# Filler TensorE transposes before the modulation matmuls and at the hand-over from attention to the expert phase

A Trainium2 kernel in raw Bass, reviewed for correctness before it was run.

## The reference

~~~python
import numpy as np
import jax
import jax.numpy as jnp
def _softmax(x, axis=-1):
    return jax.nn.softmax(x, axis=axis)
def _gelu(x):
    return jax.nn.gelu(x, approximate=True)
def _silu(x):
    return jax.nn.silu(x)
def _sigmoid(x):
    return jax.nn.sigmoid(x)
def _layernorm(x, axis=-1, eps=1e-05):
    m = jnp.mean(x, axis=axis, keepdims=True)
    v = jnp.var(x, axis=axis, keepdims=True)
    return (x - m) / jnp.sqrt(v + eps)
def _scatter_add(tgt, idx, src, axis=0):
    return tgt.at[idx].add(src)
def _segment_sum(src, seg, n):
    return jax.ops.segment_sum(src, seg, n)
kernel_name = 'mk_adaln_d1_jaxref_r4_191584'
def setup_inputs(seed: int=0):
    np.random.seed(seed)
    _w = jnp.asarray
    def _L0_attn_setup():
        import jax, jax.numpy as jnp
        import numpy as np
        D_MODEL = 256
        N_HEADS = 16
        D_HEAD = D_MODEL // N_HEADS
        EPS = 1e-06
        def _phi(x):
            return jax.nn.elu(x) + 1.0
        key = jax.random.key(seed)
        k1, k2, k3 = jax.random.split(key, 3)
        x = jax.random.normal(k1, (4, 1024, D_MODEL), dtype=jnp.float32)
        s = 1.0 / np.sqrt(D_MODEL)
        w_qkv = jax.random.uniform(k2, (3 * D_MODEL, D_MODEL), minval=-s, maxval=s, dtype=jnp.float32)
        w_out = jax.random.uniform(k3, (D_MODEL, D_MODEL), minval=-s, maxval=s, dtype=jnp.float32)
        return {'x': x, 'w_qkv': w_qkv, 'w_out': w_out}
    _L0_attn_in = _L0_attn_setup()
    def _L0_ffn_setup():
        import math
        import jax, jax.numpy as jnp
        import numpy as np
        D_MODEL = 256
        D_HIDDEN = 512
        N_EXPERTS = 8
        TOP_K = 2
        CAPACITY_FACTOR = 1.25
        def _moe_forward(x, w_router, w_gate, w_down):
            B, T, D = x.shape
            N = B * T
            xf = x.reshape(N, D)
            logits = xf.astype(jnp.float32) @ w_router.T
            gates = jax.nn.softmax(logits, axis=-1)
            topk_gates, topk_idx = jax.lax.top_k(gates, TOP_K)
            expert_mask = jax.nn.one_hot(topk_idx, N_EXPERTS, dtype=jnp.int32).sum(axis=1)
            capacity = math.ceil(N / N_EXPERTS * CAPACITY_FACTOR)
            position_in_expert = jnp.cumsum(expert_mask, axis=0) - 1
            expert_mask = expert_mask * (position_in_expert < capacity)
            keep = jnp.take_along_axis(expert_mask, topk_idx, axis=1) > 0
            topk_gates = topk_gates * keep
            topk_gates = topk_gates / (topk_gates.sum(axis=-1, keepdims=True) + 1e-06)
            hidden = jax.nn.silu(xf @ w_gate.T)
            combine = (topk_gates[:, :, None] * jax.nn.one_hot(topk_idx, N_EXPERTS, dtype=topk_gates.dtype)).sum(axis=1)
            y = jnp.zeros((N, D), dtype=x.dtype)
            for e in range(N_EXPERTS):
                y = y + combine[:, e:e + 1] * (hidden @ w_down[e].T)
            return y.reshape(B, T, D)
        key = jax.random.key(seed)
        k0, k1, k2, k3 = jax.random.split(key, 4)
        B, T = (2, 512)
        x = jax.random.normal(k0, (B, T, D_MODEL), dtype=jnp.float32)
        w_router = jax.random.normal(k1, (N_EXPERTS, D_MODEL), dtype=jnp.float32) * 0.02
        w_gate = jax.random.normal(k2, (D_HIDDEN, D_MODEL), dtype=jnp.float32) * 0.02
        w_down = jax.random.normal(k3, (N_EXPERTS, D_MODEL, D_HIDDEN), dtype=jnp.float32) * 0.02
        return {'x': x, 'w_router': w_router, 'w_gate': w_gate, 'w_down': w_down}
    _L0_ffn_in = _L0_ffn_setup()
    _L0_c = _w((lambda *s: np.random.randn(*s).astype(np.float32) * 0.05)(4, 256))
    _L0_wmod = _w((lambda *s: np.random.randn(*s).astype(np.float32) * 0.05)(256, 6 * 256) * 256 ** (-0.5))
    _d = {'L0_attn_x': _L0_attn_in['x'], 'L0_attn_w_qkv': _L0_attn_in['w_qkv'], 'L0_attn_w_out': _L0_attn_in['w_out'], 'L0_ffn_w_router': _L0_ffn_in['w_router'], 'L0_ffn_w_gate': _L0_ffn_in['w_gate'], 'L0_ffn_w_down': _L0_ffn_in['w_down'], 'L0_c': _L0_c, 'L0_wmod': _L0_wmod}
    _x0 = _d['L0_attn_x']
    _d['L0_attn_x'] = jax.random.normal(jax.random.fold_in(jax.random.key(seed), 1), (4, 2048, 256), dtype=_x0.dtype)
    del _x0
    return _d
def reference(L0_attn_x, L0_attn_w_qkv, L0_attn_w_out, L0_ffn_w_router, L0_ffn_w_gate, L0_ffn_w_down, L0_c, L0_wmod):
    def _L0_attn_ref(x, w_qkv, w_out):
        import jax, jax.numpy as jnp
        import numpy as np
        D_MODEL = 256
        N_HEADS = 16
        D_HEAD = D_MODEL // N_HEADS
        EPS = 1e-06
        def _phi(x):
            return jax.nn.elu(x) + 1.0
        B, L, D = x.shape
        H, dh = (N_HEADS, D_HEAD)
        qkv = jnp.einsum('bld,ed->ble', x, w_qkv)
        qkv = qkv.reshape(B, L, 3, H, dh).transpose(2, 0, 3, 1, 4)
        q, k, v = (_phi(qkv[0]), _phi(qkv[1]), qkv[2])
        qT = q.transpose(2, 0, 1, 3)
        kT = k.transpose(2, 0, 1, 3)
        vT = v.transpose(2, 0, 1, 3)
        S0 = jnp.zeros((B, H, dh, dh), dtype=x.dtype)
        z0 = jnp.zeros((B, H, dh), dtype=x.dtype)
        def step(carry, inp):
            S, z = carry
            q_t, k_t, v_t = inp
            S = S + k_t[..., :, None] * v_t[..., None, :]
            z = z + k_t
            num = jnp.einsum('bhde,bhd->bhe', S, q_t)
            den = jnp.maximum(jnp.sum(z * q_t, axis=-1, keepdims=True), EPS)
            return ((S, z), num / den)
        _, out = jax.lax.scan(step, (S0, z0), (qT, kT, vT))
        out = out.transpose(1, 0, 2, 3).reshape(B, L, D)
        return jnp.einsum('bld,ed->ble', out, w_out)
    def _L0_ffn_ref(x, w_router, w_gate, w_down):
        import math
        import jax, jax.numpy as jnp
        import numpy as np
        D_MODEL = 256
        D_HIDDEN = 512
        N_EXPERTS = 8
        TOP_K = 2
        CAPACITY_FACTOR = 1.25
        def _moe_forward(x, w_router, w_gate, w_down):
            B, T, D = x.shape
            N = B * T
            xf = x.reshape(N, D)
            logits = xf.astype(jnp.float32) @ w_router.T
            gates = jax.nn.softmax(logits, axis=-1)
            topk_gates, topk_idx = jax.lax.top_k(gates, TOP_K)
            expert_mask = jax.nn.one_hot(topk_idx, N_EXPERTS, dtype=jnp.int32).sum(axis=1)
            capacity = math.ceil(N / N_EXPERTS * CAPACITY_FACTOR)
            position_in_expert = jnp.cumsum(expert_mask, axis=0) - 1
            expert_mask = expert_mask * (position_in_expert < capacity)
            keep = jnp.take_along_axis(expert_mask, topk_idx, axis=1) > 0
            topk_gates = topk_gates * keep
            topk_gates = topk_gates / (topk_gates.sum(axis=-1, keepdims=True) + 1e-06)
            hidden = jax.nn.silu(xf @ w_gate.T)
            combine = (topk_gates[:, :, None] * jax.nn.one_hot(topk_idx, N_EXPERTS, dtype=topk_gates.dtype)).sum(axis=1)
            y = jnp.zeros((N, D), dtype=x.dtype)
            for e in range(N_EXPERTS):
                y = y + combine[:, e:e + 1] * (hidden @ w_down[e].T)
            return y.reshape(B, T, D)
        return _moe_forward(x, w_router, w_gate, w_down)
    x = L0_attn_x
    mod = (_silu(L0_c) @ L0_wmod).reshape(L0_c.shape[0], 6, 1, -1)
    sa, ca, ga, sb, cb, gb = (mod[:, 0], mod[:, 1], mod[:, 2], mod[:, 3], mod[:, 4], mod[:, 5])
    ga = (2 * (ga >= 0) - 1) * jnp.maximum(jnp.abs(ga), 0.25)
    gb = (2 * (gb >= 0) - 1) * jnp.maximum(jnp.abs(gb), 0.25)
    h = _layernorm(x, axis=-1) * (1 + ca) + sa
    x = x + ga * _L0_attn_ref(h, L0_attn_w_qkv, L0_attn_w_out)
    h = _layernorm(x, axis=-1) * (1 + cb) + sb
    x = x + gb * _L0_ffn_ref(h, L0_ffn_w_router, L0_ffn_w_gate, L0_ffn_w_down)
    return x
_drawn_inputs = setup_inputs
def setup_inputs(seed=0):
    import zlib
    import numpy as np
    out = dict(_drawn_inputs(seed))
    spreads = {}
    factors = {'L0_attn_w_qkv': 8.0,
     'L0_attn_w_out': 8.0,
     'L0_ffn_w_router': 5.86,
     'L0_ffn_w_gate': 5.214,
     'L0_ffn_w_down': 5.135,
     'L0_c': 4.64,
     'L0_wmod': 4.574}
    for name, (base, spread) in spreads.items():
        noise = np.random.default_rng([zlib.crc32(name.encode()), seed]).standard_normal(out[name].shape)
        drawn = base * np.exp(spread * noise) if base else spread * noise
        out[name] = jnp.asarray(drawn.astype(out[name].dtype))
    for name, factor in factors.items():
        out[name] = (out[name] * factor).astype(out[name].dtype)
    return out
~~~

## The kernel before

This version passed the check below.

Parts that the change does not touch are left out, as marked.

~~~python
from contextlib import ExitStack
import concourse.bass as bass
from concourse import mybir
F32 = mybir.dt.float32
BF16 = mybir.dt.bfloat16
F32R = mybir.dt.float32r
I32 = mybir.dt.int32
ALU = mybir.AluOpType
ACT = mybir.ActivationFunctionType
AX_X = mybir.AxisListType.X
P = 128
D = 256
DC = D // P
H = 16
DH = D // H
HC = H // DC
VW = 32
SW = DH + 1
SPLIT = ((0, 0), (0, 1), (1, 0))
BATCH = 4
SEQ = 2048
TOK = BATCH * SEQ
TILES = TOK // P
GT = 4
GROUPS = TILES // GT
GW = GT * P
TPB = SEQ // P
E = 8
F = 512
FC = F // P
CAP = 1280
SLOTS = E * CAP
ROW = D + 4 + D
BW = 256
BS = CAP // BW
BIG = 1.0e5
LN_EPS = 1e-5
DEN_EPS = 1e-6
NR = 28
def adaln_block(nc, x, wqkv, wo, wr, wg, wd, c, wmod, out, xe, mod_rows):
    with ExitStack() as ctx:
        def sb(name, shape, dt=F32):
            return ctx.enter_context(nc.sbuf_tensor(name, shape, dt))
        def ps(name):
            return ctx.enter_context(nc.psum_tensor(name, [P, 512], F32))
        def sem(name):
            return ctx.enter_context(nc.semaphore(name))
        X = sb("X", [P, TILES, D])
        QT = sb("QT", [P, 2, DC, GW])
        QM = sb("QM", [P, 2, 2, DC, P])
        KT = sb("KT", [P, 2, DC, GW])
        VA = sb("VA", [P, 2, GT, H, SW])
# ... lines 53 to 57 left out
        EX = sb("EX", [P, 2, GW])
# ... lines 59 to 73 left out
        MB = sb("MB", [P, BATCH, 3, D])
        ident = sb("ident", [P, P])
        tri = sb("tri", [P, 2, P])
        before = sb("before", [P, P], BF16)
# ... lines 78 to 122 left out
        with ExitStack() as attention:
            Sm = attention.enter_context(nc.sbuf_tensor("Sm", [P, 2, H, P], F32))
        QS = sb("QS", [P, 2, FC, BW], F32R)
        KS = sb("KS", [P, 2, DC, BW], F32R)
        VS = sb("VS", [P, 2, DC, BW], F32R)
# ... lines 128 to 146 left out
        WD = [[wq_flat[:, k * 1024:(k + 1) * 1024].rearrange("p (f n) -> p f n", f=FC) for k in range(2)],
# ... lines 148 to 150 left out
        XT = [a.rearrange("p (k c n) -> p k c n", k=2, c=DC)
# ... lines 152 to 155 left out
        PJ = [ps("PJ0"), ps("PJ1")]
        SCW = ctx.enter_context(nc.psum_tensor("SCW", [P, 4, 512], F32))
        SC = [SCW[:, k, :] for k in range(2)]
        KR, MA = SCW[:, 2, :], SCW[:, 3, :]
        OB = SCW[:, 0:2, 0:DC * P].rearrange("p b (c i) -> p b c i", c=DC)
        MD = ps("MD")
        SB = ps("SB")
# ... lines 163 to 172 left out
        fills = sem("fills")
        consts = sem("consts")
        wipe = sem("wipe")
        c_silu = sem("c_silu")
# ... lines 177 to 202 left out
        state_full = sem("state_full")
        sbd_done = sem("sbd_done")
        av_done = sem("av_done")
        ot_done = sem("ot_done")
# ... lines 207 to 239 left out
        rested = sem("rested")
        sent = [sem("sent0"), sem("sent1")]
        rows_in = [sem(f"rows_in{i}") for i in range(BS)]
        wd_in = [sem("wd_in0"), sem("wd_in1")]
# ... lines 244 to 257 left out
        N_CONST = 14
# ... lines 259 to 281 left out
        def _(sp):
# ... lines 283 to 304 left out
            def leave(i, k):
                g = i * 2 + k
                sp.wait_ge(x1_done, g * GT + GT)
                sp.dma_start(out[bass.ds(g * GW, GW), :].rearrange("(t p) d -> p t d", p=P),
                             X[:, bass.ds(g * GT, GT), :]).then_inc(stored, 16)
                at_least(sp, sent[k], i * 128)
                sp.dma_start(Hrow[:, k, :, D + 4:ROW],
                             mod_rows[bass.ds(i // 2, 1), 3 * D:4 * D].unsqueeze(1).to_broadcast([P, GT, D])
# ... lines 313 to 327 left out
            for k in range(2):
                sp.wait_ge(sent[k], 128 * (GROUPS // 2))
            sp.wait_ge(av_done, TILES)
            sp.wait_ge(route, NR * GROUPS)
            def load_rows(ep, s, n):
                S = ep * (2 * BS) + s
# ... lines 334 to 347 left out
        def _(pool):
            pool.memset(w_r[:], 0.0).then_inc(wr_zero, 1)
            pool.memset(erow[:], 0.0).then_inc(fills, 1)
            pool.memset(ident[:], 1.0).then_inc(fills, 1)
            pool.memset(tri[:], 1.0).then_inc(fills, 1)
            pool.memset(pairmask[:], 1.0).then_inc(fills, 1)
            pool.memset(before[:], 1.0).then_inc(fills, 1)
            pool.memset(ones[:], 1.0).then_inc(consts, 1)
            pool.memset(Sbd[:], 0.0).then_inc(consts, 1)
            pool.memset(mhalf[:], -0.5).then_inc(consts, 1)
            pool.memset(macc[0], 0.0).then_inc(consts, 1)
            pool.memset(e12[:], 1.0).then_inc(consts, 1)
            pool.iota(rev[:], [[-1, E]], base=E, channel_multiplier=0,
                      allow_small_or_imprecise_dtypes=True).then_inc(consts, 1)
            pool.iota(base[:], [[CAP, E]], base=0, channel_multiplier=0,
                      allow_small_or_imprecise_dtypes=True).then_inc(consts, 1)
            pool.iota(eid[:], [[1, E]], base=0, channel_multiplier=0,
                      allow_small_or_imprecise_dtypes=True).then_inc(consts, 1)
            pool.iota(carry[:], [[0, 4], [-1, 2]], base=1, channel_multiplier=0,
                      allow_small_or_imprecise_dtypes=True).then_inc(consts, 1)
            pool.wait_ge(fills, 5)
            pool.memset(erow[:, :, D + 2:D + 3], BIG).then_inc(consts, 1)
            pool.affine_select(out=ident[:], in_=ident[:], pattern=[[-1, P]], compare_op=ALU.is_equal, fill=0.0,
                               base=0, channel_multiplier=1).then_inc(consts, 1)
            pool.affine_select(out=tri[:], in_=tri[:], pattern=[[0, 2], [1, P]], compare_op=ALU.is_ge, fill=0.0,
                               base=0, channel_multiplier=-1).then_inc(consts, 1)
            pool.affine_select(out=before[:], in_=before[:], pattern=[[1, P]], compare_op=ALU.is_gt, fill=0.0,
                               base=0, channel_multiplier=-1).then_inc(consts, 1)
            pool.affine_select(out=pairmask[:], in_=pairmask[:], pattern=[[-2 * DH, GT]], compare_op=ALU.is_ge,
                               fill=0.0, base=0, channel_multiplier=1).then_inc(wipe, 1)
            pool.wait_ge(wipe, 1)
            pool.affine_select(out=pairmask[:], in_=pairmask[:], pattern=[[2 * DH, GT]], compare_op=ALU.is_ge,
                               fill=0.0, base=DH - 1, channel_multiplier=-1).then_inc(consts, 1)
            def breather(k):
                pool.tensor_tensor(idle[:, k:k + 1], mhalf[:, 0:1], mhalf[:, 0:1], ALU.add).then_inc(breath, 1)
            def slot_(it, j, n):
                T = it * 8 + j
                G = it * 2 + j // 4
# ... lines 386 to 402 left out
                def modulate():
# ... lines 404 to 407 left out
                    if gn >= 3 and q == 2:
                        pool.wait_ge(sent[hp], 128 * ((it - 1) if gp == 0 else it))
                    if q == 2:
                        number(gn - 1)
# ... lines 412 to 425 left out
                def send_row(t, k, par=1 - gp):
                    pool.indirect_dma_start(
                        xe, bass.IndirectOffsetOnAxis(sloti[:, par, k, t:t + 1], 0), Hrow[:, par, t, :], None,
                        bounds_check=SLOTS - 1, oob_is_err=False).then_inc(sent[par], 16)
                paced = tile_ok(n) and group_ok(gn - 3)
                if paced and q == 0:
# ... lines 432 to 434 left out
                if n == TILES - 1:
# ... lines 436 to 442 left out
                    send_row(1, 1, 1)
                    pool.wait_ge(sent[0], 128 * (GROUPS // 2 - 1))
                    number(GROUPS - 2)
                    pool.wait_ge(state_full, TILES)
# ... lines 447 to 455 left out
                if n == TILES:
# ... lines 457 to 464 left out
                    for t in range(1, GT):
                        for k in range(2):
                            send_row(t, k, 0)
                    pool.wait_ge(sent[1], 128 * (GROUPS // 2 - 1))
                    number(GROUPS - 1)
                    departure(GROUPS - 1)
# ... lines 471 to 478 left out
                if paced and q == 1:
                    pool.wait_ge(sc_full[1], 2 * T + 2)
                    send_row(1, 0)
                def deviations(rs, vp, nm, nb, s_vp, s_pow, s_rstd, count):
                    pool.wait_ge(s_vp, count)
                    pool.tensor_tensor(rs[:], vp[:], mhalf[:], ALU.pow).then_inc(s_pow, 1)
                    pool.wait_ge(s_pow, count)
                    pool.tensor_tensor(nb[:], nm[:], rs[:], ALU.mult).then_inc(s_rstd, 1)
                if q == 1 and gn == GROUPS - 1:
# ... lines 488 to 511 left out
                if q == 2 and group_ok(gn - 1) and gn < GROUPS - 1:
                    modulate()
            pool.wait_ge(consts, N_CONST)
            run_slots(slot_)
            def down_lo(ep, k):
                pool.wait_ge(wd_hi, ep * 2 + k + 1)
                pool.tensor_tensor(WD[k][1], WD_raw[k], WD[k][0].bitcast(F32), ALU.subtract).then_inc(wd_lo, 1)
            def give_back(ep, s, n):
                S = ep * (2 * BS) + s
# ... lines 521 to 544 left out
        def _(act):
# ... lines 546 to 552 left out
            def early(j):
# ... lines 554 to 564 left out
                if j == 11:
                    act.wait_ge(consts, N_CONST)
                    act.dma_start(xe[:, 0:D + 4].rearrange("(p n) r -> p n r", p=P),
                                  erow[:].to_broadcast([P, SLOTS // P, D + 4])).then_inc(init_out, 16)
            def stage1_transposed(it, G, cidx, bcol):
                N = G + 1
# ... lines 571 to 574 left out
            def stage1_hi(G, cidx):
                N = G + 1
                act.wait_ge(h_raw, 2 * N + cidx + 1)
                act.activation(hT[:, 0, cidx, :], hT_raw[:, cidx, :], ACT.Copy).then_inc(h_hi, 1)
            def stage1_qk(G, m, npar, n_next):
                N = G + 1
# ... lines 581 to 607 left out
            def rows_kept(g, half):
                late = g - GROUPS + 2
                act.wait_ge(sent[g % 2], 128 * (GROUPS // 2 - 1))
                act.wait_ge(back_full, 2 * late + half + 1)
                act.activation(Hrow[:, g % 2, 2 * half:2 * half + 2, 0:D],
                               PJ[half * late][:].rearrange("p (t d) -> p t d", t=2), ACT.Copy).then_inc(rows_out, 1)
            def weights(g):
# ... lines 615 to 617 left out
                if g >= 2:
                    act.wait_ge(sent[g % 2], 128 * (g // 2))
                act.activation(Hrow[:, g % 2, :, D + 3:D + 4], rk[:, 0, :].unsqueeze(2), ACT.Copy,
                               scale=-1.0, bias=float(E)).then_inc(gexp, 1)
# ... lines 622 to 637 left out
            def ln1_norm(G, gl):
                L = G + 2
# ... lines 640 to 656 left out
            def stage1_v(G, u, npar, n_next):
                N = G + 1
# ... lines 659 to 664 left out
            def slot_(it, j, n):
                T = it * 8 + j
                G = it * 2 + j // 4
# ... lines 668 to 745 left out
            def hidden(ep, s, n):
                S = ep * (2 * BS) + s
# ... lines 748 to 757 left out
            def slots_hi(ep, s, n):
                S = ep * (2 * BS) + s
# ... lines 760 to 789 left out
        def _(dve):
            dve.memset(VA[:], 1.0).then_inc(dve_setup, 1)
            def early(j):
                if j == 0:
                    dve.wait_ge(consts, N_CONST)
                    dve.tensor_reduce(parity[:, 0:1], pairmask[:], AX_X, ALU.add).then_inc(gate_fix, 1)
                    dve.wait_ge(gate_fix, 1)
# ... lines 797 to 835 left out
            def normalise_heads(T, first, second):
                on = MD[:].rearrange("p (h w) -> p h w", h=H)
                dve.wait_ge(on_full, T)
                dve.tensor_scalar(den[:].unsqueeze(2), on[:, :, DH:DH + 1], DEN_EPS, None, ALU.max).then_inc(den_done, 1)
# ... lines 840 to 847 left out
            def state(it, T, j):
# ... lines 849 to 852 left out
                dve.scalar_tensor_tensor(Sbd[:].rearrange("p c s w -> p (c s) w")[:, :, 0:SW],
                                         SB[:, 0:DC * 2 * SW].rearrange("p (h w) -> p h w", h=DC * 2),
                                         keep_it, headmask[:], ALU.mult, ALU.mult).then_inc(sbd_done, 1)
            def phi(G, m, npar):
                N = G + 1
                dst = (QT if m < 2 else KT)[:, npar, m % 2, :]
                dve.wait_ge(pj_read, 6 * N + m + 1)
                dve.scalar_tensor_tensor(dst, dst, 1.0, EX[:, m % 2, :], ALU.add, ALU.min).then_inc(phi_done, 1)
            def ln_tail(st, mv, vp, nm, s_ag, s_vp, count):
                for t in range(GT):
                    dve.bn_aggr(mv[:, t, :], st[:, t, :]).then_inc(s_ag, 1)
                dve.wait_ge(s_ag, 4 * count)
                dve.tensor_scalar(nm[:].unsqueeze(2), mv[:, :, 0:1], -1.0, None, ALU.mult)
                dve.tensor_scalar(vp[:].unsqueeze(2), mv[:, :, 1:2], LN_EPS, None, ALU.add).then_inc(s_vp, 1)
            def ln1_stats(it, G, gp):
                L = G + 2
# ... lines 869 to 914 left out
            def place(g, k):
# ... lines 916 to 939 left out
                elif k == 4:
                    if g >= 2:
                        dve.wait_ge(sent[pg], 128 * (g // 2))
                    done(dve.tensor_copy(sloti[:, pg], slot[:]))
                    done(dve.scalar_tensor_tensor(gk[:], slot[:], BIG / 2, gk[:], ALU.is_lt, ALU.mult))
# ... lines 945 to 954 left out
            def add_out(T):
                xt = X[:, bass.ds(T - 1, 1), :].rearrange("p a d -> p (a d)")
                dve.wait_ge(op_full, T)
                at_least(dve, x1_done, T - 1)
                dve.tensor_tensor(xt, xt, MD[:, 0:D], ALU.add).then_inc(x1_done, 1)
            def row_stats(tile, t):
                dve.bn_stats(st2[:, t, :], X[:, bass.ds(tile, 1), :].rearrange("p a d -> p (a d)")).then_inc(bn2, 1)
# ... lines 962 to 983 left out
            def slot_(it, j, n):
                T = it * 8 + j
                G = it * 2 + j // 4
# ... lines 987 to 1041 left out
                    ln_tail(st2, mv2, vp2, nm2, ag2, vpe2, GROUPS - 1)
                if n == TILES - 1:
                    dve.wait_ge(x1_done, n)
                    row_stats(n - 1, 2)
                    last_deviations(0, GT - 1, 1, between)
                if q == 1 and group_ok(gn - 1) and gn != GROUPS:
                    dve.wait_ge(bn2, 4 * G)
                if q == 0 and group_ok(gn + 2) and gn < 1:
                    ln1_stats(it, G, gp)
                if q == 1 and group_ok(gn + 2):
                    dve.wait_ge(bn1, 4 * (G + 3))
                while small[0] < 13:
                    between()
                if n == TILES - 3:
                    dve.wait_ge(col2_full, 1)
                    dve.tensor_copy(saca2[:].unsqueeze(2), PJ[0][:].rearrange("p (m i) -> p m i", m=2 * DC)[:, :, 0:1]
                                    ).then_inc(col2_done, 1)
            run_slots(slot_, early)
            def slots_lo(S, par):
                dve.wait_ge(xt_hi, S + 1)
                dve.tensor_tensor(XT[par][:, 1].rearrange("p c n -> p (c n)"), PJ[par][:],
                                  XT[par][:, 0].rearrange("p c n -> p (c n)").bitcast(F32),
                                  ALU.subtract).then_inc(xt_lo, 1)
            def hidden_lo(S, par):
                for hh in range(2):
                    f = slice(2 * hh, 2 * hh + 2)
                    dve.wait_ge(hid_hi, 2 * S + hh + 1)
                    dve.tensor_tensor(hid[par][1][:, f, :], hid_raw[par][:, f, :],
                                      hid[par][0][:, f, :].bitcast(F32), ALU.subtract).then_inc(hid_lo, 1)
            def slot_meta(ep, s, n):
                S, par = ep * (2 * BS) + s, s % 2
                t = bs[par]
                first, other, wa, wb, w = (t[:, 2 * i:2 * i + 2].unsqueeze(2) for i in range(5))
                row = Xr[s % BS]
                eno = eid[:, bass.ds(ep * 2 + s // BS, 1)]
                dve.wait_ge(rows_in[s % BS], 16 * (ep * 2 + s // BS + 1))
                dve.tensor_scalar(first, row[:, :, D + 3:D + 4], eno, None, ALU.is_equal).then_inc(meta, 1)
                if n >= 2:
                    dve.wait_ge(y_sent[par], 32 * (ep * BS + s // 2))
                dve.tensor_copy(desti[par][:].unsqueeze(2), row[:, :, D + 2:D + 3]).then_inc(meta, 1)
                dve.wait_ge(meta, 5 * S + 1)
                dve.tensor_scalar(other, first, -1.0, 1.0, ALU.mult, ALU.add).then_inc(meta, 1)
                dve.tensor_tensor(wa, row[:, :, D:D + 1], first, ALU.mult)
                dve.wait_ge(meta, 5 * S + 3)
                dve.tensor_tensor(wb, row[:, :, D + 1:D + 2], other, ALU.mult).then_inc(meta, 1)
                dve.wait_ge(meta, 5 * S + 4)
                dve.tensor_tensor(w, wa, wb, ALU.add).then_inc(meta, 1)
            def weighted_rows(ep, s):
                S, par = ep * (2 * BS) + s, s % 2
                dve.wait_ge(y_full, S + 1)
                dve.wait_ge(meta, 5 * S + 5)
                for a in range(2):
                    dve.scalar_tensor_tensor(Ys[par][:, a, :], (MA, MD)[par][:, a * D:(a + 1) * D],
                                             bs[par][:, 8 + a:9 + a], Xr[s % BS][:, a, D + 4:ROW],
                                             ALU.mult, ALU.mult).then_inc(ys_done, 1)
            def step_b(ep, s, n, last):
                if not (last and s + 2 >= 2 * BS):
                    slots_lo(ep * (2 * BS) + s + 2, s % 2)
                slot_meta(ep, s, n)
                if not (last and s + 1 >= 2 * BS):
                    hidden_lo(ep * (2 * BS) + s + 1, (s + 1) % 2)
                weighted_rows(ep, s)
            slots_lo(0, 0)
            slots_lo(1, 1)
            hidden_lo(0, 0)
            for s in range(2 * BS):
                step_b(0, s, s, False)
            with dve.Fori(1, E // 2 - 1) as ep:
                for s in range(2 * BS):
                    step_b(ep, s, 10, False)
            for s in range(2 * BS):
                step_b(E // 2 - 1, s, 10, True)
        @block.tensor
        def _(pe):
            mm = pe.matmul
            pe.wait_ge(c_silu, 1)
            pe.wait_ge(wm_in[0], 16)
            for m in range(2 * DC):
                for k in range(DC):
                    last = mm(MA[:, m * BATCH:(m + 1) * BATCH], wmod_sb[:, k, m * P:(m + 1) * P], cS[:, k, 0:BATCH],
                              start=(k == 0), stop=(k == DC - 1))
            last.then_inc(mod_mm, 1)
            pe.wait_ge(dve_setup, 2)
            pe.wait_ge(consts, N_CONST)
            def modulation(hh):
                if hh == 0:
                    pe.wait_ge(wm_in[1], 16)
                for k in range(DC):
                    last = mm(SC[hh][0:BATCH, :], cS[:, k, :], wmod_sb[:, k, (2 + 2 * hh) * D:(4 + 2 * hh) * D],
                              start=(k == 0), stop=(k == DC - 1))
                last.then_inc(mod_mm, 1)
            def early(j):
                if j == 4:
                    modulation(0)
                if j == 6:
                    modulation(1)
                if j == 7:
                    pe.wait_ge(w_in, 48)
            def scores(T, q, gp, tp):
                if isinstance(T, int) and T == 0:
                    pe.wait_ge(gate_fix, 3)
                pe.wait_ge(q_masked, 2 * T + 2)
                at_least(pe, sm_done, 2 * T)
                at_least(pe, ot_done, T)
                at_least(pe, at_done, T - 1)
                for cc in range(DC):
                    for r in range(4):
                        rows = slice(32 * r, 32 * r + 32)
                        last = mm(SCW[:, r, cc * 2 * P:(cc + 1) * 2 * P], KT[rows, gp, cc, q * P:(q + 1) * P],
                                  QM[rows, tp, :, cc, :], start=True, stop=True)
                        if cc == DC - 1:
                            last.then_inc(sc_full[r // 2], 1)
            def head_rows(T):
                pe.wait_ge(ot_done, T)
                at_least(pe, x1_done, T - 1)
                for i in range(4):
                    last = pe.transpose(MD[:, i * P:(i + 1) * P], OTs[:, i, :], ident[:])
                last.then_inc(on_full, 1)
            def from_state(T, q, gp):
                at_least(pe, sbd_done, T)
                pe.wait_ge(sm_done, 2 * T + 1)
                for cc in range(DC):
                    for r in range(4):
                        rows, half = slice(32 * r, 32 * r + 32), slice(64 * (r % 2), 64 * (r % 2) + 64)
                        mm(OB[half, r // 2, cc, :], Sbd[rows, cc, :, :].rearrange("p s w -> p (s w)"),
                           QT[rows, gp, cc, q * P:(q + 1) * P], start=(cc == 0), stop=False, skip_group_check=True)
            def key_rows(T, q, gp):
                pe.wait_ge(sm_done, 2 * T + 2)
                for cc in range(DC):
                    last = pe.transpose(KR[:, cc * P:(cc + 1) * P], KT[:, gp, cc, q * P:(q + 1) * P], ident[:])
                last.then_inc(knt_full, 1)
            def from_tile(T, G, q, gp, tp, part):
                if q == 0 and part == 0:
                    pe.wait_ge(pj_read, 6 * G + 6)
                for cc in range(DC):
                    for a in range(4):
                        h = cc * HC + 4 * part + a
                        last = mm(OB[32 * a:32 * a + SW, part, cc, :], VA[:, gp, q, h, :], Sm[:, tp, h, :],
                                  start=False, stop=(part == 1), skip_group_check=True)
                if part == 1:
                    last.then_inc(av_done, 1)
            def add_to_state(T, q, gp, tp, j):
                pe.wait_ge(kn_done, T + 1)
                if j == 0:
                    at_least(pe, sbd_done, T)
                    mm(SB[:, 0:DC * 2 * SW].rearrange("p (h w) -> p h w", h=DC * 2), ident[:],
                       Sbd[:, :, :, 0:SW].rearrange("p c s w -> p (c s) w"), start=True, stop=False,
                       skip_group_check=True)
                for cc in range(DC):
                    for r in range(4):
                        last = mm(SB[32 * r:32 * r + 32, cc * 2 * SW:(cc + 1) * 2 * SW],
                                  Kn[:, tp, cc * P + 32 * r:cc * P + 32 * r + 32],
                                  VA[:, gp, q, cc * HC + 2 * r:cc * HC + 2 * r + 2, :].rearrange("p s w -> p (s w)"),
                                  start=False, stop=True, skip_group_check=True)
                last.then_inc(state_full, 1)
            def attention_columns(T):
                pe.wait_ge(an_done, T)
                a = An[:].rearrange("p h e -> p (h e)")
                for cc in range(DC):
                    last = pe.transpose(MA[:, cc * P:(cc + 1) * P], a[:, cc * P:(cc + 1) * P], ident[:])
                last.then_inc(at_full, 1)
            def out_product(T, n):
# ... lines 1204 to 1206 left out
                for cc in range(DC):
                    last = mm(MD[:, 0:D], ATs[:, cc, :], w_og[:, cc, :], start=(cc == 0), stop=(cc == DC - 1))
                last.then_inc(op_full, 1)
            def stage1_transposes(G, gn):
                N = G + 1
# ... lines 1212 to 1215 left out
                for cc in range(DC):
                    for t in range(GT):
                        last = pe.transpose(PJ[cc][:, t * P:(t + 1) * P], N1[:, t, cc * P:(cc + 1) * P], ident[:])
                    last.then_inc(pj_full, 1)
            def stage1_qk(G, m):
                N = G + 1
# ... lines 1222 to 1235 left out
            def stage1_v(G, u):
                N = G + 1
# ... lines 1238 to 1246 left out
            def h2_transposes(g, gn):
# ... lines 1248 to 1259 left out
                for cc in range(DC):
                    for t in range(GT):
                        row = N2 if g == GROUPS - 2 else Hrow[:, g % 2]
                        last = pe.transpose(PJ[cc][:, t * P:(t + 1) * P], row[:, t, cc * P:(cc + 1) * P], ident[:])
                    last.then_inc(h2t_full, 1)
            def second_columns():
# ... lines 1266 to 1268 left out
                for m in range(2 * DC):
                    last = pe.transpose(PJ[0][:, m * P:(m + 1) * P],
                                        MB[:, BATCH - 1, 1 + m // DC, (m % DC) * P:(m % DC + 1) * P], ident[:])
                last.then_inc(col2_full, 1)
            def logits(g, gn, stage1):
# ... lines 1274 to 1281 left out
            def logit_rows(g):
                pe.wait_ge(lgt_done, g + 1)
                pe.transpose(PJ[1][:, P:2 * P], lgT[:], ident[:]).then_inc(lg_full, 1)
            def rows_back(g, half):
                late = g - GROUPS + 2
# ... lines 1287 to 1289 left out
                for t in (2 * half, 2 * half + 1):
                    for cc in range(DC):
                        last = pe.transpose(PJ[half * late][:, (t % 2) * D + cc * P:(t % 2) * D + (cc + 1) * P],
                                            h2T[:, cc, t * P:(t + 1) * P], ident[:])
                last.then_inc(back_full, 1)
            def last_columns(t0, t1):
# ... lines 1296 to 1298 left out
                for cc in range(DC):
                    for t in range(t0, t1):
                        last = pe.transpose(PJ[cc][:, t * P:(t + 1) * P], N1[:, t, cc * P:(cc + 1) * P], ident[:])
                    last.then_inc(h2t_full, 1)
            def last_logits(t0, t1):
# ... lines 1304 to 1328 left out
                mm(all_, before[:], mask, start=True, stop=True, skip_group_check=True)
                for t in range(GT - 1):
                    mm(all_[:, t + 1:GT, :], ones[:], mask[:, t:t + 1, :].to_broadcast([P, GT - 1 - t, E]),
                       start=False, stop=True, skip_group_check=True)
                mm(all_, ones[:], macc[g % 2].unsqueeze(1).to_broadcast([P, GT, E]), start=False, stop=True,
                   skip_group_check=True).then_inc(pos_full, 1)
            def slot_(it, j, n):
                T = it * 8 + j
                G = it * 2 + j // 4
                gn, q, gp = n // 4, j % 4, (j // 4) % 2
                tp = j % 2
                stage1 = group_ok(gn + 1)
                g, step = routing(n)
                routed = group_ok(g)
                if n >= TILES:
                    if n == TILES:
                        last_group()
                    return
                if tile_ok(n):
                    scores(T, q, gp, tp)
                if routed and step in ("first", "pick"):
                    logit_rows(g)
                if n == TILES - 3:
                    second_columns()
                if routed and step == "columns":
                    h2_transposes(g, gn)
                if stage1:
                    if q == 1:
                        stage1_qk(G, 0)
                    elif q == 2:
                        stage1_qk(G, 2)
                    elif q == 3:
                        stage1_v(G, 0)
                if routed and step == "place":
                    positions(g, gn)
                if tile_ok(n - 1):
                    head_rows(T)
                if tile_ok(n):
                    from_state(T, q, gp)
                if n == TILES - 1:
                    rows_back(GROUPS - 2, 0)
                if stage1 and q == 0:
                    stage1_transposes(G, gn)
                if tile_ok(n):
                    key_rows(T, q, gp)
                    from_tile(T, G, q, gp, tp, 0)
                if tile_ok(n - 1):
                    attention_columns(T)
                if n == TILES - 2:
                    h2_transposes(GROUPS - 2, gn)
                if tile_ok(n):
                    from_tile(T, G, q, gp, tp, 1)
                    add_to_state(T, q, gp, tp, j)
                if tile_ok(n - 1):
                    out_product(T, n)
                if stage1:
                    if q == 1:
                        if group_ok(gn - 2):
                            pe.wait_ge(taken, G - 2 + 1)
                        stage1_qk(G, 1)
                    elif q == 2:
                        stage1_qk(G, 3)
                    elif q == 3:
                        if group_ok(gn - 2):
                            pe.wait_ge(route, NR * (G - 2) + 15)
                        stage1_v(G, 1)
                if routed and step == "columns":
                    logits(g, gn, stage1)
                if n == TILES - 2:
                    logits(GROUPS - 2, gn, False)
                if n == TILES - 1:
                    rows_back(GROUPS - 2, 1)
            run_slots(slot_, early)
            pe.wait_ge(route, NR * GROUPS)
            pe.wait_ge(w_lo, 2)
            def slot_columns(ep, s, n):
                S, par = ep * (2 * BS) + s, s % 2
                pe.wait_ge(rows_in[s % BS], 16 * (ep * 2 + s // BS + 1))
                if n >= 2:
                    pe.wait_ge(xt_lo, S - 1)
                for cc in range(DC):
                    for a in range(2):
                        last = pe.transpose(PJ[par][:, cc * BW + a * P:cc * BW + (a + 1) * P],
                                            Xr[s % BS][:, a, cc * P:(cc + 1) * P], ident[:])
                last.then_inc(xt_full, 1)
            def gate(ep, s, n):
                S, par = ep * (2 * BS) + s, s % 2
                pe.wait_ge(xt_lo, S + 1)
                for hh in range(2):
                    if n >= 1:
                        pe.wait_ge(silu_done, 2 * (S - 1) + hh + 1)
                    for f in (2 * hh, 2 * hh + 1):
                        for cc in range(DC):
                            for i, (wp, xp) in enumerate(SPLIT):
                                last = mm(SC[hh][:, (f % 2) * BW:(f % 2 + 1) * BW],
                                          w_g[:, wp, cc, f * P:(f + 1) * P], XT[par][:, xp, cc, :],
                                          start=(cc + i == 0), stop=(cc == DC - 1 and i == len(SPLIT) - 1))
                    last.then_inc(gate_full, 1)
            def down(ep, s, n):
                S, par, k = ep * (2 * BS) + s, s % 2, s // BS
                if n >= 2:
                    pe.wait_ge(ys_done, 2 * (S - 1))
                pe.wait_ge(hid_lo, 2 * S + 2)
                if s % BS == 0:
                    pe.wait_ge(wd_lo, ep * 2 + k + 1)
                for a in range(2):
                    for f in range(FC):
                        for i, (hp, wp) in enumerate(SPLIT):
                            last = mm((MA, MD)[par][:, a * D:(a + 1) * D], hid[par][hp][:, f, a * P:(a + 1) * P],
                                      WD[k][wp][:, f, :], start=(f + i == 0),
                                      stop=(f == FC - 1 and i == len(SPLIT) - 1))
                last.then_inc(y_full, 1)
            def step_b(ep, s, n, last):
                for ahead, part in ((2, slot_columns), (1, gate)):
                    if not (last and s + ahead >= 2 * BS):
                        part(*((ep, s + ahead) if s + ahead < 2 * BS else (ep + 1, s + ahead - 2 * BS)), n + ahead)
                down(ep, s, n)
            slot_columns(0, 0, 0)
            slot_columns(0, 1, 1)
            gate(0, 0, 0)
            for s in range(2 * BS):
                step_b(0, s, s, False)
            with pe.Fori(1, E // 2 - 1) as ep:
                for s in range(2 * BS):
                    step_b(ep, s, 10, False)
            for s in range(2 * BS):
                step_b(E // 2 - 1, s, 10, True)
def kernel(L0_attn_x, L0_attn_w_qkv, L0_attn_w_out, L0_ffn_w_router, L0_ffn_w_gate, L0_ffn_w_down, L0_c, L0_wmod):
    import numpy as np
    import concourse.bacc as bacc
    from concourse.bass_utils import run_bass_kernel_spmd
    def chunked(a):
        a = np.asarray(a)
        return np.ascontiguousarray(a.reshape(DC, P, -1).transpose(1, 0, 2))
    wdn = np.asarray(L0_ffn_w_down).transpose(0, 2, 1).reshape(E, FC, P, D).transpose(0, 2, 1, 3)
    arrays = {
        "x": np.ascontiguousarray(np.asarray(L0_attn_x).reshape(TOK, D)),
        "wqkv": chunked(np.asarray(L0_attn_w_qkv).T),
        "wo": chunked(np.asarray(L0_attn_w_out).T),
        "wr": chunked(np.asarray(L0_ffn_w_router).T),
        "wg": chunked(np.asarray(L0_ffn_w_gate).T),
        "wd": np.ascontiguousarray(wdn.reshape(E * P, FC * D)),
        "c": chunked(np.asarray(L0_c).T),
        "wmod": chunked(L0_wmod),
    }
    nc = bacc.Bacc("TRN2", target_bir_lowering=False, num_devices=1)
    ins = [nc.dram_tensor(k, a.shape, F32, kind="ExternalInput").ap() for k, a in arrays.items()]
    out = nc.dram_tensor("out", (TOK, D), F32, kind="ExternalOutput").ap()
    xe = nc.dram_tensor("slot_rows", (SLOTS, ROW), F32, kind="Internal").ap()
    mod_rows = nc.dram_tensor("mod_rows", (BATCH, 4 * D), F32, kind="Internal").ap()
    adaln_block(nc, *ins, out, xe, mod_rows)
# ... lines 1480 to 1482 left out
~~~

## The change

The change keeps the PE array busy in three places where it would otherwise idle, so that its clock gate is open when the real matmuls begin. A helper `spin` issues identity transposes into a PSUM bank that holds nothing live: `MD` around the first modulation product, and `SB` after the last attention tile. The wait on `consts` moves ahead of the first burst because `ident` is its operand. The last burst is held until routing is done, the state has been read out, and six of the last group's eight row scatters have landed, so that it ends close to the arrival of the first expert rows.

~~~diff
--- before.py
+++ after.py
@@ -1113,17 +1113,22 @@
                 step_b(E // 2 - 1, s, 10, True)
         @block.tensor
         def _(pe):
             mm = pe.matmul
+            def spin(bank, count):
+                for i in range(count):
+                    pe.transpose(bank[:, (i % 4) * P:(i % 4 + 1) * P], ident[:], ident[:])
+            pe.wait_ge(consts, N_CONST)
+            spin(MD, 10)
             pe.wait_ge(c_silu, 1)
             pe.wait_ge(wm_in[0], 16)
             for m in range(2 * DC):
                 for k in range(DC):
                     last = mm(MA[:, m * BATCH:(m + 1) * BATCH], wmod_sb[:, k, m * P:(m + 1) * P], cS[:, k, 0:BATCH],
                               start=(k == 0), stop=(k == DC - 1))
             last.then_inc(mod_mm, 1)
+            spin(MD, 6)
             pe.wait_ge(dve_setup, 2)
-            pe.wait_ge(consts, N_CONST)
             def modulation(hh):
                 if hh == 0:
                     pe.wait_ge(wm_in[1], 16)
                 for k in range(DC):
@@ -1400,8 +1405,11 @@
                     rows_back(GROUPS - 2, 1)
             run_slots(slot_, early)
             pe.wait_ge(route, NR * GROUPS)
             pe.wait_ge(w_lo, 2)
+            pe.wait_ge(sbd_done, TILES)
+            pe.wait_ge(sent[1], 128 * (GROUPS // 2 - 1) + 16 * 6)
+            spin(SB, 20)
             def slot_columns(ep, s, n):
                 S, par = ep * (2 * BS) + s, s % 2
                 pe.wait_ge(rows_in[s % BS], 16 * (ep * 2 + s // BS + 1))
                 if n >= 2:
~~~

## The check

The check is the build for the chip, then a run in the instruction-level simulator with its race detector on. The run must end, and the outputs must be finite and agree with the reference within bounds. The ways it can end:

A. it passes
B. a data race: two accesses to the same memory (SBUF, PSUM or DRAM) that nothing orders, a PSUM bank conflict among them
C. a semaphore race: a wait that different increments can meet, or an increment or clear that is not ordered with a wait and can change what the wait sees
D. deadlock or hang: instructions wait on each other for ever, whether the build finds the cycle, the simulator stops, or the run times out
E. NaN or inf turns up in an output or on the way
F. wrong values: finite, but they differ from the reference by more than the check allows
G. a read of memory that was never written or still holds another tile's data, or an access out of bounds
H. the build refuses the kernel: no space, an operand or instruction that the hardware rules do not allow, or a check of the builder such as low-precision accumulation
I. the chip stops the program with an error

## The review, before the run

**The wait on `sent[1]`.** The new line is `pe.wait_ge(sent[1], 128 * (GROUPS // 2 - 1) + 16 * 6)`. GROUPS is 64 / 4 = 16, so the threshold is 128 * 7 + 96 = 992. Each `send_row` is an indirect DMA with `.then_inc(sent[par], 16)`. A group has GT * 2 = 8 of them, and the final count is 1024, which SP awaits with `128 * (GROUPS // 2)`. The threshold is therefore reached and cannot hang.

It does fall inside a batch, however. When the last odd group departs, eight scatters can be in flight on one semaphore, worth 128 in all, and the wait asks for 96. No visible line makes PE or Pool wait between the sixth and seventh scatter. As the Trainium skill's page "DMA: Bandwidth & Descriptors" says, a transfer's increments come from up to 16 engines that finish independently, and transfers on one queue are not ordered in completion. Ninety-six can be six whole scatters, another six, or parts of all eight.

Every earlier visible wait on these semaphores is at a batch boundary, such as `i * 128`, `128 * (g // 2)` or `128 * (GROUPS // 2 - 1)`. A new batch cannot start early, because DVE waits for `sent[pg]` at `128 * (g // 2)` before it rewrites `sloti`. Those thresholds have one meaning. The new one does not, even though no data hangs on it, since `spin(SB, 20)` touches nothing the scatters touch. A detector that checks which increments satisfy a wait should object. The kernel's own care points the same way: `rows_in` has one semaphore per in-flight slot, and `wd_in` and `wm_in` are split.

**`sbd_done` at TILES.** `state` increments it once per call. If DVE skipped the call after the last tile, the count would stop at 63 and PE would hang. `state_full` reaches TILES, since Pool already waits for it, and `from_state` needs `sbd_done >= T`. The call site is left out, so a small doubt remains.

**`SB` bank.** The last PE accumulation is in program order before the burst. The known DVE reader is `state`, closed by the `sbd_done` wait. If routing also borrows columns of `SB`, `route >= NR * GROUPS` closes its chain. The expert phase uses `PJ`, `SC`, `MA` and `MD`, so `SB` is free.

**`MD` bank.** No visible code reads or writes `MD` before `head_rows`. Its DVE reader waits for `on_full`, which comes after both bursts in PE order. The later `transpose` and `mm` calls overwrite what the bursts left.

**`ident` and `consts`.** Nine direct increments (`ones`, `Sbd`, `mhalf`, `macc`, `e12`, `rev`, `base`, `eid`, `carry`) and five after `fills` make 14. Pool waits only for its own `fills` and `wipe` up to there, so moving the wait earlier creates no cycle. Later PE users of the constants remain covered.

**Counts.** `spin` increments nothing, so `mod_mm`, `on_full`, `state_full` and the rest are unchanged. `c_silu` does not depend on this PE wait.

**Shapes and legality.** The operands are fp32 [128, 128] into 128-column slices at 0, 128, 256 and 384 of a 512-column bank. `head_rows` already uses the same form. Repeated PE writes to one slice are in program order. Accumulation groups are no new matter: `scores` already reuses the bank where `OB`, written with `skip_group_check=True` as `SB` is, ended with `stop=False`.

**Numerics.** No result consumes the filler values, and they are zeros and ones.

The place deserving least trust is the threshold 992 on `sent[1]`, met by any mix of eight concurrent DMA completions. It passes only if the simulator treats completions on the Pool queue as ordered, and no visible line settles that.

Chances: A 20%, B 5%, C 63%, D 7%, E 0.5%, F 1%, G 1%, H 2%, I 0.5%.

Forecast: C.

## The result

The version failed with a semaphore race.

~~~text
SemaphoreRace: PE (I-13278) waits for semaphore $179 sent1 >= 992, which can be met by Pool (I-1407) (incremented it to 912), Pool (I-1410) (incremented it to 928), Pool (I-1413) (incremented it to 944), Pool (I-1416) (incremented it to 960), Pool (I-1419) (incremented it to 976), Pool (I-1422) (incremented it to 992) and also by Pool (I-1413) (incremented it to 944), Pool (I-1416) (incremented it to 960), Pool (I-1419) (incremented it to 976), Pool (I-1422) (incremented it to 992), Pool (I-1425) (incremented it to 1008), Pool (I-1428) (incremented it to 1024): on hardware the wait may pass after either.
~~~

## The repair

A later version passed the same check. Against the failing version:

~~~diff
--- before.py
+++ after.py
@@ -1401,20 +1401,20 @@
                     logits(g, gn, stage1)
                 if n == TILES - 2:
                     logits(GROUPS - 2, gn, False)
                 if n == TILES - 1:
                     rows_back(GROUPS - 2, 1)
             run_slots(slot_, early)
             pe.wait_ge(route, NR * GROUPS)
             pe.wait_ge(w_lo, 2)
             pe.wait_ge(sbd_done, TILES)
-            pe.wait_ge(sent[1], 128 * (GROUPS // 2 - 1) + 16 * 6)
-            spin(SB, 20)
+            pe.wait_ge(rested, GROUPS)
+            spin(SB, 100)
             def slot_columns(ep, s, n):
                 S, par = ep * (2 * BS) + s, s % 2
                 pe.wait_ge(rows_in[s % BS], 16 * (ep * 2 + s // BS + 1))
                 if n >= 2:
                     pe.wait_ge(xt_lo, S - 1)
                 for cc in range(DC):
                     for a in range(2):
                         last = pe.transpose(PJ[par][:, cc * BW + a * P:cc * BW + (a + 1) * P],
                                             Xr[s % BS][:, a, cc * P:(cc + 1) * P], ident[:])
~~~

## Why

**The fault.** The added line is `pe.wait_ge(sent[1], 128 * (GROUPS // 2 - 1) + 16 * 6)`. GROUPS is 16, so the threshold is 128 * 7 + 96 = 992. Each row scatter on this semaphore ends in `.then_inc(sent[par], 16)`, and a group issues eight of them (GT * 2), worth 128. After seven odd groups the count is 896, and the last odd group takes it to 1024.

Before numbering the last group, Pool runs `pool.wait_ge(sent[1], 128 * (GROUPS // 2 - 1))`, which is 896. The earlier seven batches have therefore landed, and only the last batch is left to raise the count. Its eight scatters are the instructions in the message: I-1407, I-1410, I-1413, I-1416, I-1419, I-1422, I-1425 and I-1428. In the run they took the count to 912, 928, 944, 960, 976, 992, 1008 and 1024.

The PE wait needs 96 above 896, so any six of these eight suffice if their completions are unordered. The message gives two such sets. One is the first six, I-1407 to I-1422. The other is the last six, I-1413 to I-1428, which leaves out I-1407 and I-1410. The wait does not say which six scatters have landed, and the checker refuses it.

The printed waits on the same semaphores at `128 * (g // 2)`, `128 * (GROUPS // 2 - 1)` and `128 * (GROUPS // 2)` ask for whole batches. The version before the change had these waits and passed, so the checker found no second set of increments for any of them.

**The repair.** The line that counts is the replacement of the `sent[1]` wait by `pe.wait_ge(rested, GROUPS)`. PE then no longer waits for `sent[1]` at 992, part-way through a batch of scatters, so the reported ambiguity is gone.

This is a cure. The wait protected no data. `spin(SB, 20)` reads `ident` and writes `SB`, while the scatters read `Hrow` and `sloti` and write `xe`. The version before the change had no such wait and passed. The order that the expert phase needs after the scatters comes from SP, which waits for `sent[k]` at `128 * (GROUPS // 2)` before rows are loaded, and from PE's `rows_in` wait in `slot_columns`.

The change from 20 to 100 transposes has nothing to do with the race; it only sets how long the burst lasts. The two `spin(MD, ...)` bursts, the earlier `consts` wait and the `sbd_done` wait are untouched by the repair, and the version with them passed.

**Not settled.** The increments of `rested` are in lines left out. The passing run shows that it reaches GROUPS and that the wait is accepted, but not which event it marks. Whether deleting the `sent[1]` wait with nothing in its place would pass is not run. Waiting for the whole batch, 1024, should also remove the ambiguity, but is not run. No timing is shown, so whether any burst helps speed is open.

## On a chip

The ambiguity is real on the chip: the Trainium skill's page "DMA: Bandwidth & Descriptors" says that a transfer's increments come from up to 16 engines finishing independently, so 992 does not tell which scatters have landed. By the code, the harm would be limited to the burst starting at a varying moment, because it touches only `ident` and `SB` and later readers have their own waits. No chip run is shown.

## The review in hindsight

The review was right, for the reason the tool gave. The deciding step was to compute 992, see that it "does fall inside a batch", and conclude that "Ninety-six can be six whole scatters, another six, or parts of all eight". It also saw that the wait could be a fault although no data hung on it.

To show that a new batch cannot start early, it named DVE's `sent[pg]` wait in `place`, which covers the last odd group as well. For that group Pool's own `pool.wait_ge(sent[1], 128 * (GROUPS // 2 - 1))`, printed just before `number(GROUPS - 1)`, shows the same thing.

The remaining doubt was whether the simulator treats completions on the Pool queue as ordered. The message settles that it does not. The doubt about `sbd_done` reaching TILES is closed by the repaired version, which keeps that wait and passes.

## What to carry to other kernels

When several DMAs in flight increment one semaphore, check that the total awaited includes all of them, and that no further transfer can add to the semaphore before all of them have landed. For any threshold inside the batch, count how many different subsets can reach it; more than one is a semaphore race. This applies equally to a wait added only to time filler work, since the checker judges which increments can meet the wait and not what the waiter does next. If a finer point is needed, use a separate semaphore for each transfer in flight, or a counter whose threshold only one set of increments can meet.
